# A change to a kernel

A Trainium2 kernel in Tile. Each change is traced through the code before it is run; then its result is given, and at the end why.

## The inputs

The reference program's inputs, by name, type and shape:

~~~text
L0_attn_x: float32 [16, 256, 256]
L0_attn_W_q: float32 [256, 256]
L0_attn_W_kv: float32 [256, 256]
L0_attn_W_o: float32 [256, 256]
L0_ffn_select_weight: float32 [8, 256, 8]
L0_ffn_select_mean_diff: float32 [8, 256]
L0_ffn_imp_center: float32 [8]
L0_ffn_imp_slope: float32 [8]
L0_ffn_lora_update: float32 [8, 256, 8]
L0_ffn_lora_degen: float32 [8, 256, 8]
L0_ffn_bias_w: float32 [8, 256]
L0_ffn_debias_w: float32 [8, 256]
L1_attn_W_qkv: float32 [768, 256]
L1_attn_W_o: float32 [256, 256]
L1_ffn_W_fc: float32 [1024, 256]
L1_ffn_W_proj: float32 [256, 1024]
~~~

## The kernel

This version passes the check below.

~~~python
from contextlib import ExitStack
import numpy as np
import concourse.bass as bass
import concourse.tile as tile
from concourse import mybir
from concourse.bass import ds, ts
from concourse._compat import with_exitstack
F32 = mybir.dt.float32
BF16 = mybir.dt.bfloat16
AF = mybir.ActivationFunctionType
ALU = mybir.AluOpType
AX = mybir.AxisListType
PSUM = bass.MemoryType.PSUM
P = 128
D = 256
S = 256
NB = 16
GB = 4
NG = NB // GB
H = 16
HD = 16
NE = 8
NR = 8
HID = 1024
GROUP = 64
NJ = 3 * D // HD
ZQ = H * S
VW = 18
LN_EPS = 1e-5
RMS_EPS = float(np.finfo(np.float32).eps)
TINY = 1e-8
C_ID, C_TRI, C_ONE, C_REV, C_MASK, C_FT, C_INV = 0, 128, 384, 386, 394, 530, 1042
C_ALL = C_INV + 3 * 2 * P
def constants():
    c = np.zeros((P, C_ALL), np.float64)
    c[:, C_ID : C_ID + P] = np.eye(P)
    c[:, C_TRI : C_TRI + S] = np.arange(S)[None, :] >= np.arange(P)[:, None]
    c[16::32, C_ONE] = 1.0
    c[:, C_REV : C_REV + NE] = NE - np.arange(NE)
    for n in range(NE):
        c[n, C_MASK + n * NR : C_MASK + (n + 1) * NR] = -1.0
        c[n, C_MASK + 64 + n * NR : C_MASK + 64 + (n + 1) * NR] = -1.0
        c[n, C_MASK + 128 + n] = 1.0
    n = np.arange(HD)
    f = np.zeros((HD, 2, 8))
    inv = np.zeros((3, HD, 8))
    for k in range(8):
        co, si = np.cos(2 * np.pi * k * n / HD), np.sin(2 * np.pi * k * n / HD)
        alt = (-1.0) ** n
        f[:, 0, k] = co / np.sqrt(16 if k == 0 else 8)
        f[:, 1, k] = alt / 4 if k == 0 else -si / np.sqrt(8)
        inv[0, :, k] = co / 16
        inv[1, :, k] = alt / 16 if k == 0 else -co / 16
        inv[2, :, k] = 0 if k == 0 else -si / 16
    ft = np.zeros((H, HD, 2, H, 8))
    iv = np.zeros((3, H, HD, H, 8))
    for h in range(H):
        ft[h, :, :, h, :] = f
        iv[:, h, :, h, :] = inv
    ft = ft.reshape(2, P, 2 * P)
    iv = iv.reshape(3, 2, P, P)
    for e in range(2):
        c[:, C_FT + e * 256 : C_FT + (e + 1) * 256] = ft[e]
        for m in range(3):
            at = C_INV + (m * 2 + e) * P
            c[:, at : at + P] = iv[m, e]
    return c.astype(np.float32)
@with_exitstack
def forward(ctx, tc, x, wq, wkv, wo0T, f0, degen, cs, wqkvT, wo1T, wfc, wproj, cst, out):
    nc = tc.nc
    V, A, G, T = nc.vector, nc.scalar, nc.gpsimd, nc.tensor
    const = ctx.enter_context(tc.tile_pool(name="const", bufs=1))
    ps_mm = ctx.enter_context(tc.tile_pool(name="ps_mm", bufs=3, space=PSUM))
    ps_sc = ctx.enter_context(tc.tile_pool(name="ps_sc", bufs=4, space=PSUM))
    ps_av = ctx.enter_context(tc.tile_pool(name="ps_av", bufs=1, space=PSUM))
    def bank(shape):
        return ps_mm.tile(shape, F32, tag="mm", name="mm")
    small = const.tile([P, C_FT], F32, name="small")
    nc.sync.dma_start(small, cst[:, 0:C_FT])
    ident = small[:, C_ID : C_ID + P]
    tri = small[:, C_TRI : C_TRI + S]
    onerow = small[:, C_ONE : C_ONE + 1]
    rev = small[:, C_REV : C_REV + NE]
    ones = const.tile([P, P], F32, name="ones")
    V.memset(ones, 1.0)
    mhalf = const.tile([P, 2 * 2 * H], F32, name="mhalf")
    V.memset(mhalf, -0.5)
    wf = const.tile([P, 2, 2, 2, P], F32, name="wf")
    gi = const.tile([P, 3, D], F32, name="gi")
    r0 = const.tile([P, 2, 136], F32, name="r0")
    r0b = const.tile([P, 136], F32, name="r0b")
    dg = const.tile([72, D], F32, name="dg")
    slope = const.tile([P, NE], F32, name="slope")
    center = const.tile([P, NE], F32, name="center")
    wp = const.tile([P, 2, NJ, 32], F32, name="wp")
    wo1 = const.tile([P, 2, D], F32, name="wo1")
    w1T = const.tile([P, 2, HID], F32, name="w1T")
    w2T = const.tile([P, HID // P, D], F32, name="w2T")
    xp = ctx.enter_context(tc.tile_pool(name="xp", bufs=2))
    def load_x(b):
        xt = xp.tile([P, 2, D], F32, tag="x", name="x")
        nc.sync.dma_start(xt, x[b].rearrange("(t p) d -> p t d", p=P))
        return xt
    loaded = {}
    with tc.tile_pool(name="setup", bufs=1) as sp:
        fi = sp.tile([P, C_ALL - C_FT], F32, name="fi")
        nc.sync.dma_start(fi, cst[:, C_FT:C_ALL])
        wqs = sp.tile([P, 2, 2, D], F32, name="wqs")
        nc.sync.dma_start(wqs[:, 0], wq.rearrange("(c p) d -> p c d", p=P))
        nc.sync.dma_start(wqs[:, 1], wkv.rearrange("(c p) d -> p c d", p=P))
        wos = sp.tile([P, 2, D], F32, name="wos")
        nc.sync.dma_start(wos, wo0T.rearrange("(c p) e -> p c e", p=P))
        loaded[0], loaded[1] = load_x(0), load_x(1)
        f0s = sp.tile([P, 2, 144], F32, name="f0s")
        nc.sync.dma_start(f0s, f0.rearrange("(c p) f -> p c f", p=P))
        nc.sync.dma_start(dg, degen)
        nc.sync.dma_start(center, cs[0:1, :].partition_broadcast(P))
        nc.sync.dma_start(slope, cs[1:2, :].partition_broadcast(P))
        wqr = sp.tile([P, 2, 3 * D], F32, name="wqr")
        nc.sync.dma_start(wqr, wqkvT.rearrange("(c p) e -> p c e", p=P))
        nc.sync.dma_start(wo1, wo1T.rearrange("(c p) e -> p c e", p=P))
        for s in range(2):
            for dc in range(2):
                ps = bank([P, 2, P])
                for e in range(2):
                    T.matmul(
                        ps.rearrange("p a f -> p (a f)"),
                        wqs[:, s, e, ts(dc, P)],
                        fi[:, ts(e, 256)],
                        start=(e == 0),
                        stop=(e == 1),
                    )
                V.tensor_copy(wf[:, dc, :, s, :], ps)
        for m in range(3):
            ps = bank([P, D])
            for e in range(2):
                at = C_INV - C_FT + (m * 2 + e) * P
                T.matmul(ps, fi[:, at : at + P], wos[:, e, :], start=(e == 0), stop=(e == 1))
            V.tensor_copy(gi[:, m, :], ps)
        V.tensor_copy(r0[:, :, 0:128], f0s[:, :, 0:128])
        V.tensor_scalar(r0[:, :, 128:136], f0s[:, :, 128:136], -2.0, None, ALU.mult)
        ps = bank([NE, 136])
        for lo, hi, by in ((0, 64, 128), (128, 136, 128), (64, 128, 136)):
            for c in range(2):
                T.matmul(
                    ps[:, lo:hi], f0s[:, c, by : by + NE], f0s[:, c, lo:hi],
                    start=(c == 0), stop=(c == 1),
                )
        rows = sp.tile([NE, 136], F32, name="rows")
        V.tensor_tensor(rows, ps, small[0:NE, C_MASK : C_MASK + 136], ALU.mult)
        ps = bank([P, 136])
        T.matmul(ps, ones[0:NE, :], rows, start=True, stop=True)
        V.tensor_copy(r0b, ps)
        G.memset(wp, 0.0)
        for c in range(2):
            G.tensor_copy(wp[:, c, :, 0:HD], wqr[:, c, :].rearrange("p (j d) -> p j d", d=HD))
        def ternary(w_dram, pool_tag, n_rows, n_cols):
            rc, gc = n_rows // P, n_cols // GROUP
            ng = rc * gc
            w = sp.tile([P, rc, n_cols], F32, tag="tw", name="tw")
            nc.sync.dma_start(w, w_dram.rearrange("(c p) f -> p c f", p=P))
            wg = w.rearrange("p c (g k) -> p (c g) k", k=GROUP)
            wb = sp.tile([P, ng, GROUP], BF16, tag="twb", name="twb")
            V.tensor_copy(wb, wg)
            tot = sp.tile([P, ng], F32, tag="ttot", name="ttot")
            V.tensor_reduce(tot, wb, AX.X, ALU.add, apply_absolute_value=True)
            sb = sp.tile([P, ng], BF16, tag="tsb", name="tsb")
            V.tensor_scalar(sb, tot, 1.0 / GROUP, None, ALU.mult)
            tiny = sp.tile([P, 1], BF16, tag="tiny", name="tiny")
            V.memset(tiny, TINY)
            sc = sp.tile([P, ng], F32, tag="tsc", name="tsc")
            V.tensor_tensor(sc, sb, tiny.to_broadcast([P, ng]), ALU.max)
            th = sp.tile([P, 2, ng], F32, tag="tth", name="tth")
            V.tensor_scalar(th[:, 0], sc, 257.0 / 512.0, None, ALU.mult)
            V.tensor_scalar(th[:, 1], sc, -257.0 / 512.0, None, ALU.mult)
            def wide(a):
                return a.unsqueeze(2).to_broadcast([P, ng, GROUP])
            up = sp.tile([P, ng, GROUP], F32, tag="tup", name="tup")
            dn = sp.tile([P, ng, GROUP], F32, tag="tdn", name="tdn")
            V.tensor_tensor(up, wb, wide(th[:, 0]), ALU.is_gt)
            V.tensor_tensor(dn, wb, wide(th[:, 1]), ALU.is_lt)
            G.tensor_tensor(up, up, dn, ALU.subtract)
            V.tensor_tensor(up, up, wide(sc), ALU.mult)
            G.tensor_tensor(up, up, wg, ALU.subtract)
            G.tensor_tensor(up, up, wg, ALU.add)
            return up.rearrange("p (c g) k -> p c (g k)", c=rc)
        t1 = ternary(wfc, "fc", HID, D)
        for kc in range(2):
            for q in range(2):
                ps = bank([P, 4, P])
                for i in range(4):
                    T.transpose(ps[:, i, :], t1[:, q * 4 + i, ts(kc, P)], ident)
                A.copy(w1T[:, kc, ts(q, 512)], ps.rearrange("p i f -> p (i f)"))
        t2 = ternary(wproj, "proj", D, HID)
        for q in range(4):
            ps = bank([P, 2, 2, P])
            for i in range(2):
                for c in range(2):
                    T.transpose(ps[:, i, c, :], t2[:, c, ts(q * 2 + i, P)], ident)
            A.copy(
                w2T[:, q * 2 : q * 2 + 2, :].rearrange("p i f -> p (i f)"),
                ps.rearrange("p i c f -> p (i c f)"),
            )
    wk = ctx.enter_context(tc.tile_pool(name="wk", bufs=2))
    one = ctx.enter_context(tc.tile_pool(name="one", bufs=1))
    st = ctx.enter_context(tc.tile_pool(name="st", bufs=4))
    def transposed(src, tag, bufs):
        ps = bank([P, 2, S])
        for t in range(2):
            for c in range(2):
                T.transpose(ps[:, c, ts(t, P)], src[:, t, ts(c, P)], ident)
        xT = wk.tile([P, 2, S], F32, tag=tag, name=tag, bufs=bufs)
        A.copy(xT, ps)
        return xT
    def rsqrt(dst, src, scale, eps, n):
        G.tensor_scalar(dst, src, scale, eps, ALU.mult, ALU.add)
        G.tensor_tensor(dst, dst, mhalf[:, 0:n], ALU.pow)
    def layernorm(y, dst):
        sta = st.tile([P, 2, 6], F32, tag="sta", name="sta")
        mv = st.tile([P, 2, 2], F32, tag="mv", name="mv")
        for t in range(2):
            V.bn_stats(sta[:, t, :], y[:, t, :])
            V.bn_aggr(mv[:, t, :], sta[:, t, :])
        rs = st.tile([P, 2], F32, tag="rs", name="rs")
        rsqrt(rs, mv[:, :, 1], 1.0, LN_EPS, 2)
        for t in range(2):
            V.tensor_scalar(
                dst[:, t, :], y[:, t, :], mv[:, t, 0:1], rs[:, t : t + 1], ALU.subtract, ALU.mult
            )
    x2s, x2Ts, x3s = {}, {}, {}
    def front(b):
        xt = loaded.pop(b) if b in loaded else load_x(b)
        xT = transposed(xt, "xT", 2)
        yield
        pq = []
        ss = st.tile([P, 2, 2 * H], F32, tag="ss", name="ss")
        for t in range(2):
            ps = bank([P, 2, 2 * H, 8])
            for c in range(2):
                T.matmul(
                    ps.rearrange("p a s k -> p (a s k)"),
                    xT[:, c, ts(t, P)],
                    wf[:, c].rearrange("p a s f -> p (a s f)"),
                    start=(c == 0),
                    stop=(c == 1),
                )
            sq = wk.tile([P, 2, 2 * H, 8], F32, tag="sq", name="sq", bufs=1)
            A.activation(sq, ps, AF.Square)
            V.tensor_reduce(ss[:, t, :], sq.rearrange("p a s k -> p s a k"), AX.XY, ALU.add)
            pq.append(ps)
        rn = st.tile([P, 2, 2 * H], F32, tag="rn", name="rn")
        G.tensor_tensor(
            rn.rearrange("p t s -> p (t s)"),
            ss.rearrange("p t s -> p (t s)"),
            mhalf,
            ALU.pow,
        )
        qk = []
        for t in range(2):
            n = wk.tile([P, 2, 2 * H, 8], F32, tag="qk", name="qk")
            V.tensor_tensor(
                n, pq[t], rn[:, t, :].unsqueeze(1).unsqueeze(3).to_broadcast([P, 2, 2 * H, 8]), ALU.mult
            )
            qk.append(n.rearrange("p a (s h) k -> p a s (h k)", s=2))
        yield
        ps = bank([P, 2, S])
        for a in range(2):
            for t in range(2):
                T.transpose(ps[:, a, ts(t, P)], qk[t][:, a, 0, :], ident)
        qT = wk.tile([P, 2, S], F32, tag="qT", name="qT", bufs=1)
        A.copy(qT, ps)
        cu = bank([P, 2, S])
        for a in range(2):
            T.matmul(cu[:, a, :], qk[0][:, a, 1, :], tri, start=True, stop=False)
            T.matmul(cu[:, a, P:S], qk[1][:, a, 1, :], tri[:, 0:P], start=False, stop=True)
        pd = wk.tile([P, 3, S], F32, tag="pd", name="pd", bufs=1)
        cr = wk.tile([P, S], F32, tag="cr", name="cr", bufs=1)
        V.tensor_tensor(pd[:, 0:2, :], qT, cu, ALU.mult)
        V.tensor_tensor(pd[:, 2, :], qT[:, 0, :], cu[:, 1, :], ALU.mult)
        V.tensor_tensor(cr, qT[:, 1, :], cu[:, 0, :], ALU.mult)
        G.tensor_tensor(pd[:, 2, :], pd[:, 2, :], cr, ALU.add)
        yield
        ps = bank([P, 2, D])
        for t in range(2):
            for m in range(3):
                T.matmul(ps[:, t, :], pd[:, m, ts(t, P)], gi[:, m, :], start=(m == 0), stop=(m == 2))
        y = wk.tile([P, 2, D], F32, tag="y", name="y")
        V.tensor_tensor(y, ps, xt, ALU.add)
        x1 = wk.tile([P, 2, D], F32, tag="x1", name="x1", bufs=1)
        layernorm(y, x1)
        yield
        xT = transposed(x1, "xT", 2)
        x1sq = st.tile([P, 2], F32, tag="x1sq", name="x1sq")
        for t in range(2):
            sq = wk.tile([P, D], F32, tag="sq1", name="sq1", bufs=1)
            A.activation(sq, x1[:, t, :], AF.Square, accum_out=x1sq[:, t : t + 1])
        ps = bank([P, 2, 136])
        for t in range(2):
            for c in range(2):
                T.matmul(ps[:, t, :], xT[:, c, ts(t, P)], r0[:, c, :], start=(c == 0), stop=(c == 1))
        f = wk.tile([P, 2, 136], F32, tag="f", name="f", bufs=1)
        V.tensor_tensor(f, ps, r0b.unsqueeze(1).to_broadcast([P, 2, 136]), ALU.add)
        yield
        c2 = wk.tile([P, 2, 64], F32, tag="c2", name="c2", bufs=1)
        G.tensor_tensor(c2, f[:, :, 0:64], f[:, :, 0:64], ALU.mult)
        def e16(name):
            return st.tile([P, 2, NE], F32, tag=name, name=name, bufs=2)
        def per_token(a):
            return a.unsqueeze(2).to_broadcast([P, 2, NE])
        def per_expert(a):
            return a.unsqueeze(1).to_broadcast([P, 2, NE])
        num = e16("num")
        V.tensor_reduce(num, c2.rearrange("p t (n s) -> p t n s", s=NR), AX.X, ALU.add)
        z = e16("z")
        V.tensor_tensor(z, f[:, :, 128:136], per_token(x1sq), ALU.add)
        V.reciprocal(z, z)
        V.tensor_tensor(z, num, z, ALU.mult)
        V.tensor_tensor(z, z, per_expert(center), ALU.subtract)
        V.tensor_tensor(z, z, per_expert(slope), ALU.mult)
        gate = e16("gate")
        A.activation(gate, z, AF.Exp, scale=-1.0)
        V.tensor_scalar(gate, gate, 1.0, None, ALU.add)
        V.reciprocal(gate, gate)
        top = st.tile([P, 2], F32, tag="top", name="top", bufs=2)
        V.tensor_reduce(top, gate, AX.X, ALU.max)
        oh = e16("oh")
        V.tensor_tensor(oh, gate, per_token(top), ALU.is_equal)
        V.tensor_tensor(oh, oh, per_expert(rev), ALU.mult)
        first = st.tile([P, 2], F32, tag="first", name="first", bufs=2)
        V.tensor_reduce(first, oh, AX.X, ALU.max)
        V.tensor_tensor(oh, oh, per_token(first), ALU.is_equal)
        keep = st.tile([P, 2], F32, tag="keep", name="keep", bufs=2)
        V.tensor_scalar(keep, top, -1.0, 2.0, ALU.mult, ALU.add)
        mk = wk.tile([P, 2, 72], F32, tag="mk", name="mk", bufs=1)
        V.tensor_tensor(mk[:, :, 64:72], oh, per_token(top), ALU.mult)
        for t in range(2):
            V.tensor_tensor(
                mk[:, t, 0:64].rearrange("p (n r) -> p n r", r=NR),
                f[:, t, 64:128].rearrange("p (n r) -> p n r", r=NR),
                mk[:, t, 64:72].unsqueeze(2).to_broadcast([P, NE, NR]),
                ALU.mult,
            )
        yield
        ps = bank([72, 2, P])
        for t in range(2):
            T.transpose(ps[:, t, :], mk[:, t, :], ident)
        mT = wk.tile([72, 2, P], F32, tag="mT", name="mT", bufs=1)
        A.copy(mT, ps)
        ps = bank([P, 2, D])
        for t in range(2):
            T.matmul(ps[:, t, :], mT[:, t, :], dg, start=True, stop=True)
        y = wk.tile([P, 2, D], F32, tag="y", name="y")
        for t in range(2):
            V.scalar_tensor_tensor(
                y[:, t, :], x1[:, t, :], keep[:, t : t + 1], ps[:, t, :], ALU.mult, ALU.add
            )
        x2 = wk.tile([P, 2, D], F32, tag="x2", name="x2", bufs=2 * GB)
        layernorm(y, x2)
        x2s[b] = x2
        yield
        x2Ts[b] = transposed(x2, "x2T", GB)
        yield
    def attention(i):
        zt = one.tile([P, NJ * S], F32, tag="zt", name="zt")
        ztv = zt.rearrange("p (l j) -> p j l", j=NJ)
        for jp in range(NJ // 2):
            ps = ps_sc.tile([P, 2, S], F32, tag="sc", name="sc")
            for jj in range(2):
                for c in range(2):
                    for g in range(GB):
                        T.matmul(
                            ps[32 * g : 32 * g + 32, jj, :],
                            wp[:, c, jp * 2 + jj, :],
                            x2Ts[i * GB + g][:, c, :],
                            start=(c == 0),
                            stop=(c == 1),
                        )
            dst = ztv[:, jp * 2 : jp * 2 + 2, :]
            if jp % 2:
                V.tensor_scalar(dst, ps, onerow, None, ALU.add)
            else:
                A.activation(dst, ps, AF.Identity, bias=onerow)
            if jp % 2:
                yield
        def part(g, rows, which, h, at=0, n=S):
            lo = which * ZQ + h * S + at
            return zt[32 * g : 32 * g + rows, lo : lo + n]
        nm = one.tile([P, GB, H, 2], F32, tag="nm", name="nm")
        for h in range(H):
            sc = [ps_sc.tile([P, 2, S], F32, tag="sc", name="sc") for _ in range(GB)]
            for t in range(2):
                for g in range(GB):
                    T.matmul(
                        sc[g][:, t, :], part(g, HD, 0, h, t * P, P), part(g, HD, 1, h),
                        start=True, stop=True,
                    )
            for g in range(GB):
                V.tensor_reduce(nm[:, g, h, :], sc[g], AX.X, ALU.max, negate=True)
            yield
        ps = bank([P, P])
        T.transpose(ps, nm.rearrange("p g h t -> p (g h t)"), ident)
        nmT = one.tile([P, P], F32, tag="nmT", name="nmT")
        A.copy(nmT, ps)
        for g in range(GB):
            nc.sync.dma_start(
                zt[32 * g + HD : 32 * g + HD + 1, 0:ZQ].rearrange("o (c q) -> o c q", q=P),
                nmT[32 * g : 32 * g + 32, :],
            )
        v = one.tile([P, GB, H, 2, VW], F32, tag="v", name="v")
        for g in range(GB):
            for half in range(2):
                ps = bank([P, 8, 2, VW])
                for h in range(8):
                    for c in range(2):
                        T.transpose(
                            ps[:, h, c, :],
                            part(g, VW, 2, half * 8 + h, c * P, P),
                            ident[32 * g : 32 * g + VW, 32 * g : 32 * g + VW],
                        )
                A.copy(v[:, g, ts(half, 8)], ps)
            yield
        o = one.tile([P, 2 * GB, D], F32, tag="o", name="o")
        def weights(h):
            sc = [ps_sc.tile([P, 2, S], F32, tag="sc", name="sc") for _ in range(GB)]
            for c in range(2):
                for g in range(GB):
                    T.matmul(
                        sc[g][:, c, :], part(g, HD + 1, 1, h, c * P, P), part(g, HD + 1, 0, h),
                        start=True, stop=True,
                    )
            es = []
            for g in range(GB):
                e = wk.tile([P, 2, S], F32, tag="es", name="es", bufs=6)
                A.activation(e, sc[g], AF.Exp, scale=HD ** -0.5)
                es.append(e)
            return es
        def values(h, es):
            av = ps_av.tile([P, 2 * GB, VW], F32, tag="av", name="av")
            for g in range(GB):
                for t in range(2):
                    for c in range(2):
                        T.matmul(
                            av[:, g * 2 + t, :], es[g][:, c, ts(t, P)], v[:, g, h, c, :],
                            start=(c == 0), stop=(c == 1),
                        )
            rc = st.tile([P, 2 * GB, 1], F32, tag="rc", name="rc")
            V.reciprocal(rc, av[:, :, HD : HD + 1])
            V.tensor_tensor(
                o[:, :, ts(h, HD)], av[:, :, 0:HD], rc.to_broadcast([P, 2 * GB, HD]), ALU.mult
            )
        for h in range(H):
            values(h, weights(h))
            yield
        for g in range(GB):
            b = i * GB + g
            oT = transposed(o[:, 2 * g : 2 * g + 2, :], "xT", 2)
            ps = bank([P, 2, D])
            for t in range(2):
                for c in range(2):
                    T.matmul(ps[:, t, :], oT[:, c, ts(t, P)], wo1[:, c, :], start=(c == 0), stop=(c == 1))
            y = wk.tile([P, 2, D], F32, tag="y", name="y")
            V.tensor_tensor(y, ps, x2s.pop(b), ALU.add)
            x3 = wk.tile([P, 2, D], F32, tag="x3", name="x3", bufs=GB)
            layernorm(y, x3)
            x3s[b] = x3
            yield
    def back(b):
        x3 = x3s.pop(b)
        xT = transposed(x3, "xT", 2)
        yield
        h = wk.tile([P, HID // P, S], F32, tag="h", name="h", bufs=1)
        acc = wk.tile([P, 2, S], F32, tag="acc", name="acc", bufs=1)
        for q in range(HID // P // 2):
            ps = bank([P, 2, S])
            for i in range(2):
                for c in range(2):
                    T.matmul(
                        ps[:, i, :], w1T[:, c, ts(q * 2 + i, P)], xT[:, c, :], start=(c == 0), stop=(c == 1)
                    )
            r = wk.tile([P, 2, S], F32, tag="r", name="r")
            A.activation(r, ps, AF.Relu)
            hq = h[:, q * 2 : q * 2 + 2, :]
            V.tensor_tensor(hq, r, r, ALU.mult)
            if q == 0:
                G.tensor_tensor(acc, hq, hq, ALU.mult)
            else:
                h2 = wk.tile([P, 2, S], F32, tag="h2", name="h2", bufs=1)
                G.tensor_tensor(h2, hq, hq, ALU.mult)
                G.tensor_tensor(acc, acc, h2, ALU.add)
            yield
        ps = bank([P, 2, D])
        for t in range(2):
            for k in range(HID // P):
                T.matmul(
                    ps[:, t, :], h[:, k, ts(t, P)], w2T[:, k, :], start=(k == 0), stop=(k == HID // P - 1)
                )
        pm = bank([P, 2])
        for t in range(2):
            for i in range(2):
                T.matmul(pm[:, t : t + 1], acc[:, i, ts(t, P)], ones[:, 0:1], start=(i == 0), stop=(i == 1))
        ms = st.tile([P, 2], F32, tag="ms", name="ms")
        V.tensor_copy(ms, pm)
        rs = st.tile([P, 2], F32, tag="rr", name="rr")
        rsqrt(rs, ms, 1.0 / HID, RMS_EPS, 2)
        y = wk.tile([P, 2, D], F32, tag="y", name="y")
        for t in range(2):
            V.scalar_tensor_tensor(
                y[:, t, :], ps[:, t, :], rs[:, t : t + 1], x3[:, t, :], ALU.mult, ALU.add
            )
        yo = wk.tile([P, 2, D], F32, tag="yo", name="yo", bufs=1)
        layernorm(y, yo)
        nc.sync.dma_start(out[b].rearrange("(t p) d -> p t d", p=P), yo)
        yield
    def together(a, b):
        live = [a, b]
        while live:
            live = [s for s in live if next(s, live) is not live]
    def rest(i):
        if i > 0:
            for g in range(GB):
                yield from back((i - 1) * GB + g)
        if i + 1 < NG:
            for g in range(GB):
                yield from front((i + 1) * GB + g)
    for g in range(GB):
        for _ in front(g):
            pass
    for i in range(NG):
        together(attention(i), rest(i))
    for g in range(GB):
        for _ in back((NG - 1) * GB + g):
            pass
def kernel(**inputs):
    import concourse.bacc as bacc
    from concourse.bass_utils import run_bass_kernel_spmd
    a = {k: np.asarray(v) for k, v in inputs.items()}
    dn = lambda w: np.transpose(w, (1, 0, 2)).reshape(D, NE * NR)
    arrays = {
        "x": a["L0_attn_x"],
        "wq": a["L0_attn_W_q"],
        "wkv": a["L0_attn_W_kv"],
        "wo0T": a["L0_attn_W_o"].T,
        "f0": np.concatenate(
            [
                dn(a["L0_ffn_select_weight"]),
                dn(a["L0_ffn_lora_update"]),
                a["L0_ffn_select_mean_diff"].T,
                a["L0_ffn_debias_w"].T,
            ],
            axis=1,
        ),
        "degen": np.concatenate(
            [np.transpose(a["L0_ffn_lora_degen"], (0, 2, 1)).reshape(NE * NR, D), a["L0_ffn_bias_w"]], axis=0
        ),
        "cs": np.stack([a["L0_ffn_imp_center"], a["L0_ffn_imp_slope"]]),
        "wqkvT": a["L1_attn_W_qkv"].T,
        "wo1T": a["L1_attn_W_o"].T,
        "wfc": a["L1_ffn_W_fc"],
        "wproj": a["L1_ffn_W_proj"],
        "cst": constants(),
    }
    arrays = {f"in_{k}": np.ascontiguousarray(v) for k, v in arrays.items()}
    nc = bacc.Bacc("TRN2", target_bir_lowering=False, num_devices=1)
    args = [
        nc.dram_tensor(k, v.shape, mybir.dt.from_np(v.dtype), kind="ExternalInput").ap() for k, v in arrays.items()
    ]
    o = nc.dram_tensor("out_0", (NB, S, D), F32, kind="ExternalOutput").ap()
    with tile.TileContext(nc) as tc:
        forward(tc, *args, o)
    r = run_bass_kernel_spmd(nc, [arrays], core_ids=[0])
    return r.results[0]["out_0"]
~~~

## The check

Each version is built for the chip and then run in the instruction-level simulator with its race detector on. The run must end, and the outputs must be finite and agree with the reference within bounds. A version can fail by a data race, a semaphore race, a deadlock, NaN or inf, wrong values, a read of memory that it has not written, or a refusal by the build. The simulator fills memory that was never written with NaN and refuses most reads of bytes that still belong to an earlier tile. Tile gives a tile its slot at its first write; tiles of one tag take their slots in the order in which the code first writes them, while other ready work may be reordered; a deadlock over slots is found when the kernel is built.

## Change 1, to the kernel above

~~~diff
--- before.py
+++ after.py
@@ -3,7 +3,7 @@
 import concourse.bass as bass
 import concourse.tile as tile
 from concourse import mybir
-from concourse.bass import ds, ts
+from concourse.bass import ts
 from concourse._compat import with_exitstack
 F32 = mybir.dt.float32
 BF16 = mybir.dt.bfloat16
@@ -24,18 +24,18 @@
 HID = 1024
 GROUP = 64
 NJ = 3 * D // HD
+JT = 8
 ZQ = H * S
 VW = 18
 LN_EPS = 1e-5
 RMS_EPS = float(np.finfo(np.float32).eps)
 TINY = 1e-8
-C_ID, C_TRI, C_ONE, C_REV, C_MASK, C_FT, C_INV = 0, 128, 384, 386, 394, 530, 1042
+C_ID, C_TRI, C_REV, C_MASK, C_FT, C_INV = 0, 128, 384, 392, 528, 1040
 C_ALL = C_INV + 3 * 2 * P
 def constants():
     c = np.zeros((P, C_ALL), np.float64)
     c[:, C_ID : C_ID + P] = np.eye(P)
     c[:, C_TRI : C_TRI + S] = np.arange(S)[None, :] >= np.arange(P)[:, None]
-    c[16::32, C_ONE] = 1.0
     c[:, C_REV : C_REV + NE] = NE - np.arange(NE)
     for n in range(NE):
         c[n, C_MASK + n * NR : C_MASK + (n + 1) * NR] = -1.0
@@ -79,7 +79,6 @@
     nc.sync.dma_start(small, cst[:, 0:C_FT])
     ident = small[:, C_ID : C_ID + P]
     tri = small[:, C_TRI : C_TRI + S]
-    onerow = small[:, C_ONE : C_ONE + 1]
     rev = small[:, C_REV : C_REV + NE]
     ones = const.tile([P, P], F32, name="ones")
     V.memset(ones, 1.0)
@@ -92,10 +91,16 @@
     dg = const.tile([72, D], F32, name="dg")
     slope = const.tile([P, NE], F32, name="slope")
     center = const.tile([P, NE], F32, name="center")
-    wp = const.tile([P, 2, NJ, 32], F32, name="wp")
+    wqr = const.tile([P, 2, 3 * D], F32, name="wqr")
     wo1 = const.tile([P, 2, D], F32, name="wo1")
     w1T = const.tile([P, 2, HID], F32, name="w1T")
     w2T = const.tile([P, HID // P, D], F32, name="w2T")
+    chunks = []
+    for i in range(2):
+        cb = const.tile([P, JT, GB, 32], F32, name=f"chunks{i}")
+        G.memset(cb, 0.0)
+        G.memset(cb[:, :, :, HD : HD + 1], 1.0)
+        chunks.append(cb)
     xp = ctx.enter_context(tc.tile_pool(name="xp", bufs=2))
     def load_x(b):
         xt = xp.tile([P, 2, D], F32, tag="x", name="x")
@@ -116,7 +121,6 @@
         nc.sync.dma_start(dg, degen)
         nc.sync.dma_start(center, cs[0:1, :].partition_broadcast(P))
         nc.sync.dma_start(slope, cs[1:2, :].partition_broadcast(P))
-        wqr = sp.tile([P, 2, 3 * D], F32, name="wqr")
         nc.sync.dma_start(wqr, wqkvT.rearrange("(c p) e -> p c e", p=P))
         nc.sync.dma_start(wo1, wo1T.rearrange("(c p) e -> p c e", p=P))
         for s in range(2):
@@ -151,9 +155,6 @@
         ps = bank([P, 136])
         T.matmul(ps, ones[0:NE, :], rows, start=True, stop=True)
         V.tensor_copy(r0b, ps)
-        G.memset(wp, 0.0)
-        for c in range(2):
-            G.tensor_copy(wp[:, c, :, 0:HD], wqr[:, c, :].rearrange("p (j d) -> p j d", d=HD))
         def ternary(w_dram, pool_tag, n_rows, n_cols):
             rc, gc = n_rows // P, n_cols // GROUP
             ng = rc * gc
@@ -363,24 +364,29 @@
     def attention(i):
         zt = one.tile([P, NJ * S], F32, tag="zt", name="zt")
         ztv = zt.rearrange("p (l j) -> p j l", j=NJ)
-        for jp in range(NJ // 2):
-            ps = ps_sc.tile([P, 2, S], F32, tag="sc", name="sc")
-            for jj in range(2):
+        for step in range(2 * NJ // JT):
+            t, jt = divmod(step, NJ // JT)
+            cb = chunks[step % 2]
+            ps = bank([P, GB, JT, HD])
+            for g in range(GB):
                 for c in range(2):
-                    for g in range(GB):
-                        T.matmul(
-                            ps[32 * g : 32 * g + 32, jj, :],
-                            wp[:, c, jp * 2 + jj, :],
-                            x2Ts[i * GB + g][:, c, :],
-                            start=(c == 0),
-                            stop=(c == 1),
-                        )
-            dst = ztv[:, jp * 2 : jp * 2 + 2, :]
-            if jp % 2:
-                V.tensor_scalar(dst, ps, onerow, None, ALU.add)
-            else:
-                A.activation(dst, ps, AF.Identity, bias=onerow)
-            if jp % 2:
+                    T.matmul(
+                        ps[:, g].rearrange("p j d -> p (j d)"),
+                        x2Ts[i * GB + g][:, c, ts(t, P)],
+                        wqr[:, c, ts(jt, JT * HD)],
+                        start=(c == 0),
+                        stop=(c == 1),
+                    )
+            V.tensor_copy(cb[:, :, :, 0:HD].rearrange("p j g d -> p g j d"), ps)
+            for jq in range(JT // 4):
+                ps = ps_sc.tile([P, 4, P], F32, tag="sc", name="sc")
+                for jj in range(4):
+                    T.transpose(ps[:, jj, :], cb[:, jq * 4 + jj].rearrange("p g d -> p (g d)"), ident)
+                dst = ztv[:, jt * JT + jq * 4 : jt * JT + jq * 4 + 4, ts(t, P)]
+                if jq % 2:
+                    V.tensor_copy(dst, ps)
+                else:
+                    A.copy(dst, ps)
                 yield
         def part(g, rows, which, h, at=0, n=S):
             lo = which * ZQ + h * S + at
@@ -484,9 +490,8 @@
             if q == 0:
                 G.tensor_tensor(acc, hq, hq, ALU.mult)
             else:
-                h2 = wk.tile([P, 2, S], F32, tag="h2", name="h2", bufs=1)
-                G.tensor_tensor(h2, hq, hq, ALU.mult)
-                G.tensor_tensor(acc, acc, h2, ALU.add)
+                G.tensor_tensor(r, hq, hq, ALU.mult)
+                G.tensor_tensor(acc, acc, r, ALU.add)
             yield
         ps = bank([P, 2, D])
         for t in range(2):
@@ -507,9 +512,8 @@
             V.scalar_tensor_tensor(
                 y[:, t, :], ps[:, t, :], rs[:, t : t + 1], x3[:, t, :], ALU.mult, ALU.add
             )
-        yo = wk.tile([P, 2, D], F32, tag="yo", name="yo", bufs=1)
-        layernorm(y, yo)
-        nc.sync.dma_start(out[b].rearrange("(t p) d -> p t d", p=P), yo)
+        layernorm(y, y)
+        nc.sync.dma_start(out[b].rearrange("(t p) d -> p t d", p=P), y)
         yield
     def together(a, b):
         live = [a, b]
~~~

### Trace

1. The hunks in the diff's order:
 - Import: `ds` dropped.
 - Constants: `JT = 8` added, `C_ONE` removed, later offsets move down by 2.
 - `constants` and `forward`: the one-column and `onerow` go.
 - `const` pool: `wp` is replaced by `wqr`; two tiles `chunks0` and `chunks1` are added, memset to 0, with column 16 set to 1.0.
 - Setup: the `wqr` tile moves out of `sp`; the fill of `wp` is removed.
 - `attention` projection: 12 steps. Each takes a bank from tag `mm`, copies to `cb`, takes two `sc` tiles for transposes, writes `zt`, and yields twice.
 - `back`: `h2` is replaced by `r`; `yo` is replaced by `y` in place.

2. Constants. `C_REV` is 384..392, `C_MASK` 392..528 (136 columns), `C_FT` 528..1040 (512), and `C_INV` 1040, so `C_INV - C_FT` is still 512 and `fi` still has 1280 columns. No remaining line uses `ds`, `onerow`, `C_ONE` or `wp`. This closes.

3. Is the projection's arithmetic the same? `divmod(step, 6)` gives step 0 (t=0, jt=0), step 5 (0, 5), step 6 (1, 0) and step 11 (1, 5).
 - The matmul has stationary `x2Ts[..][:, c, ts(t, P)]` [128,128] and moving `wqr[:, c, ts(jt, 128)]`; it gives tokens by 128 columns, which are 8 chunks of 16. `[P, 4, 8, 16]` is 512 fp32, one 2 KiB bank.
 - Each g closes its c=0, c=1 pair before the next g starts. A later `start` clears bits and not data, as the Trainium skill's PSUM page states, so finished sums stay.
 - `cb[:, jq*4+jj]` flattens to 128 columns 32g+d; its transpose puts (g,d) on partition 32g+d. Destination j runs from jt*8+jq*4, ending at 44..47, and l is `ts(t, P)`.
 - Row 16 is 1.0 and rows 17..31 are 0 from the memsets; the copy writes only 0:16. `part(g, VW, 2, ...)` reads rows 0..17, all written.
 The values agree.

4. Operands and space. GpSimd writes only SBUF in the memsets. DVE reads PSUM once per copy, with three free dims. A transpose tile `[P, 4, P]` fp32 is one bank, like the other `sc` tiles. In `const`, minus 12288 (`wp`), plus 6144 (`wqr`), plus 8192 (`chunks`), minus 8 is +2040 bytes; `wk` loses 2048 twice. After setup the total falls; during setup `sp` loses 6144. The two `chunks` tiles carry distinct names. This closes.

5. Does `back` stay correct? `G.tensor_tensor(r, hq, hq, ...)` overwrites `r` after DVE has read it for `hq`; Tile tracks that WAR, and `acc` then reads `r`. `layernorm(y, y)` finishes `bn_stats` and `bn_aggr` for both t before either write, and the final `tensor_scalar` has exactly equal input and output patterns. The output DMA holds `y` until it has landed; tag `y` has two slots. No fault here.

6. Does the new use of `mm` inside the projection meet a slot problem? `together` runs one `next` of attention, then one of `rest`. With two yields per step, step s traces its matmuls at attention's `next` 2s+1: step 0 at 1, step 8 at 17, step 9 at 19, step 11 at 23. For i=0, `rest` starts directly with `front(4)`.

7. `front` has eight yields: after `xT`, `qk`, `pd`, `x1`, `f`, `mk`, `x2` and `x2Ts`. So `x2Ts[4]` is traced at `rest` 8 and `x2Ts[5]` at `rest` 16. Tag `x2T` has `bufs=GB`, 4 slots, held by `x2Ts[0..3]`. Every projection step reads all four, the last reads being in step 11 (`next` 23). The copies `A.copy(xT, ps)` that first write `x2Ts[4]` and `x2Ts[5]` therefore cannot get a slot until step 11's matmuls have run.

8. What do those two copies hold meanwhile? In `transposed`, `ps = bank([P, 2, S])` is written by the PE without needing the `x2T` slot, and is released only by the blocked copy. From `rest` 8 one of the three `mm` slots is stuck; from `rest` 16, two are.

9. Middle trip, `rest` 17: `front(6)` takes the third slot for `xT`, and its copy frees it (`xT` has two slots, used only by the fronts here). Attention 18 takes no `mm` tile. `rest` 18 is the `pq` segment of `front(6)`: t=0 writes one bank and t=1 must write another. `pq[0]` is freed only by `V.tensor_tensor(n, pq[t], rn...)`; `rn` comes from all of `ss`, which needs t=1's bank. So two `mm` slots are needed at once and one is available.

10. Can step 9, 10 or 11 run first? Their banks are of tag `mm` and are written in code after `pq[1]` (attention 19, 21 and 23, after `rest` 18). Tiles of one tag are first written in code order, so they stay behind `pq[1]`. The cycle is: `pq[1]` waits for an `mm` slot; the slots belong to `pq[0]`, which waits for `pq[1]`, and to the banks of `x2Ts[4]` and `x2Ts[5]`; those wait for `x2Ts[0..3]` to be released; that waits for steps 9 to 11, which wait behind `pq[1]`.

11. Did the old loop have this cycle? It wrote its projections into `ps_sc` tiles and had 12 yields, so at most the one `x2Ts[4]` bank waited, and the projections needed no `mm` slot to free it. Its passing is consistent with this count.

12. Weighing: arithmetic, offsets, in-place writes and space all close. The slot cycle of steps 7 to 10 follows from trace order in the first `together` and does not depend on timing. It should be found when the kernel is built, before any value is computed. The forecast is a deadlock over the `mm` and `x2T` slots.

Verdict before the run: it deadlocks (chance of passing: 5 in 100).

### Result

The version deadlocked.

~~~text
DeadlockException: Deadlock detected!
Tile x2T_1063 (needed by I-1064, InstTensorCopy from kernel.py::214) is waiting for a slot of tag 'x2T' (without tag= or offset=, a tile's tag is its name) of pool 'wk' (bufs=4); all of that tag's slots are held by x2T_400, x2T_542, x2T_686, x2T_830.
Tile x_3470 (needed by I-3471, InstDMACopy from kernel.py::107) is waiting for a slot of tag 'x' (without tag= or offset=, a tile's tag is its name) of pool 'xp' (bufs=2); all of that tag's slots are held by x_1313, x_1546.
Tile mm_1335 (needed by I-1336, InstMatmult from kernel.py::241) is waiting for a slot of tag 'mm' (without tag= or offset=, a tile's tag is its name) of pool 'ps_mm' (bufs=3); all of that tag's slots are held by mm_1058, mm_1290, mm_1329.
If the tiles on a line above must be live at the same time, raise bufs= for their tag or give some of them another tag.
  line 572, in kernel: with tile.TileContext(nc) as tc:
~~~

## Trying a fix

Trace steps 7 to 10 found this. `x2T_1063` is `x2Ts[4]`, against slots 400 to 830 of `x2Ts[0..3]`; `mm_1058` and `mm_1290` are the transpose banks of `x2Ts[4]` and `x2Ts[5]`, `mm_1329` is `pq[0]`, and `mm_1335` is `pq[1]`. Likely `x_3470` only queues behind them. A repair must trace step 11 before `x2Ts[5]`; one `yield` per step does that.

~~~diff
--- before.py
+++ after.py
@@ -388,5 +388,5 @@
                 else:
                     A.copy(dst, ps)
-                yield
+            yield
         def part(g, rows, which, h, at=0, n=S):
             lo = which * ZQ + h * S + at
~~~

Step 11 now comes at attention 12, after `x2Ts[4]` at `rest` 8 but before `x2Ts[5]` at 16. Only one `mm` bank is stuck meanwhile; the two others cover `pq` and, in turn, each projection bank, which its copy frees. The projection again has the old loop's 12 yields, so later phases interleave as before, and no space is added. The remaining risk is an uncounted wait or a value fault that the deadlock hid. Chance of passing: 88 in 100.

The patched version passed the check.

The run confirms that one `yield` per step removes the slot cycle; the patched version was not run on a chip. It does not time the lost chance to interleave `rest` between the two transpose groups of a step. The patch cures the fault and keeps the whole new projection otherwise. "A repair must trace step 11 before `x2Ts[5]`" is too strict: tracing it before `pq[0]` at `rest` 18 also breaks this cycle, since the third `mm` slot is then still free for the projection banks in turn. Moving the `x2T` transposition out of `front` is another place to mend.

## Why change 1 failed

The rule that decides the case, that one tag's tiles are first written in the order of the code, is in the check's text. It keeps steps 9 to 11 behind `pq[1]` although their inputs are ready. Before the change the projection took `ps_sc` tiles and ended at trip 12, before a second `x2T` copy was traced.

On a chip. The build stops while the instructions are being ordered, so no program exists and nothing reaches a chip.

The trace in hindsight. The forecast was right, and steps 7 to 10 decided it. The message gives the three `mm` holders without their roles, which fit the count. Recounted and standing: +2040 bytes in `const` (6144 + 8192 - 12288 - 8), 12 projection steps, 12 yields in the old loop. Step 10 rests on the check's rule that one tag is written in code order, and the deadlock agrees with it. The deadlocked version never ran the arithmetic of step 3 or the in-place layernorm of step 5; both are unchanged in the patched version, whose outputs passed the check.

To carry over. When a change moves a loop onto a pool tag shared with an interleaved generator, count by trip which of that tag's slots are held by tiles whose only reader waits for a slot that the loop itself must free.
